# A change to a kernel

A Trainium2 kernel in raw Bass. Each change is traced through the code before it is run; then its result is given, and at the end why.

## The inputs

The reference program's inputs, by name, type and shape:

~~~text
x: float32 [128, 64, 1024]
itok_B_8_3872: int32 [128]
L0_cond_log_dt: float32 [64]
L0_cond_C: float32 [64, 64, 2]
L0_cond_log_A_real: float32 [64, 64]
L0_cond_A_imag: float32 [64, 64]
L0_cond_D: float32 [64]
L0_ffn_route_w: float32 [8, 1024]
L0_ffn_A: float32 [8, 16, 1024]
L0_ffn_Bw: float32 [8, 1024, 16]
~~~

## The kernel

This version passes the check below. Parts that the changes do not touch are left out, as marked.

~~~python
import concourse.bass as bass
import numpy as np
from concourse import mybir
from contextlib import ExitStack
F32 = mybir.dt.float32
F32R = mybir.dt.float32r
I32 = mybir.dt.int32
ALU = mybir.AluOpType
ACT = mybir.ActivationFunctionType
AX = mybir.AxisListType
P = 128
ROUND = 12582912.0
TURN = 6.283185
def conv_ffn_kernel(nc, x, lens, log_dt, Cw, log_A_real, A_imag, D, route_w, Aw, Bw, out):
    B, H, L = x.shape
    N = A_imag.shape[1]
    E, R, _ = Aw.shape
    ER = E * R
    NB = L // P
    NE = NB // 2
    Q = 2 * P
    NS = NE - 1
    NW = ER + E
# ... lines 24 to 28 left out
    with ctx:
# ... lines 30 to 33 left out
        def sem(name):
            return ctx.enter_context(nc.semaphore(name))
        ident = sb("ident", [P, P])
# ... lines 37 to 39 left out
        quarter = sb("quarter", [P, 1])
# ... lines 41 to 48 left out
        A_rev = sb("A_rev", [P, NB, P])
        route_rev = sb("route_rev", [E, NB, P])
        B_nat = sb("B_nat", [P, NB, ER])
        Wt = sb("Wt", [P, NB, NW])
# ... lines 53 to 57 left out
        V, VH, VL, RHO = range(4)
        LR, M0, M1, BR, CK = range(5)
        pack1 = sb("pack1", [H, 4, 2, N])
        pack2 = sb("pack2", [H, 5, 2, N])
        tab1 = sb("tab1", [P, 4, H])
        tab2 = sb("tab2", [P, 5, H])
        FIRST = 4
        RHO_PARTS = [(0, 2 * FIRST), (2 * FIRST, H - 2 * FIRST)]
# ... lines 66 to 76 left out
        em1 = sb("em1", [H, N])
# ... lines 78 to 80 left out
        err = sb("err", [H, N])
        turns_of = sb("turns_of", [H, 2, N])
        Lm1 = sb("Lm1", [H, 2, N])
        Lre = sb("Lre", [H, N])
        prod = sb("prod", [H, 2, 2, N])
        cprod = sb("cprod", [H, 2, 2, N])
        Craw = sb("Craw", [H, 2, N])
        CA = sb("CA", [H, 2, N])
        warm = sb("warm", [P, 1])
        phase = sb("phase", [H, 2, N])
        rr = sb("rr", [H, 2 * N])
        er = sb("er", [H, 2 * N])
        sine = sb("sine", [H, 2, N])
        sine_half = sb("sine_half", [H, 2, N])
        cm1 = sb("cm1", [H, 2, N])
# ... lines 96 to 121 left out
        Shi = [sb(f"Shi{s}", [P, NS * P], F32R) for s in range(2)]
        Slo = [sb(f"Slo{s}", [P, NS * P], F32R) for s in range(2)]
        Y = sb("Y", [P, 2, NE, P])
# ... lines 125 to 132 left out
        psX = [bank("psXe"), bank("psXo")]
        psY = [bank("psYe"), bank("psYo")]
        psS = bank("psS")
        psZ = bank("psZ")
        psO = [bank("psO0"), bank("psO1")]
# ... lines 138 to 143 left out
        in_D = sem("in_D")
# ... lines 145 to 147 left out
        pad_done = sem("pad_done")
        consts = sem("consts")
        cols_set = sem("cols_set")
        zero_row = sem("zero_row")
# ... lines 152 to 157 stand in the diff
        den_set = sem("den_set")
        rden_set = sem("rden_set")
        ca_set = sem("ca_set")
        g_set = sem("g_set")
        tabs_turned = sem("tabs_turned")
        tab_done = sem("tab_done")
        rho_done = sem("rho_done")
        mag_done = sem("mag_done")
# ... lines 166 to 171 stand in the diff
        blo_set = sem("blo_set")
        x_in = [sem(f"x_in{s}") for s in range(4)]
        k_out = [sem(f"k_out{s}") for s in range(2)]
        t_in = [sem(f"t_in{s}") for s in range(2)]
# ... lines 176 to 190 left out
        b_mm = sem("b_mm")
# ... lines 192 to 208 left out
        y_mm = sem("y_mm")
        y_masked = sem("y_masked")
# ... lines 211 to 236 left out
        EDGES = list(range(0, H + 1, FIRST))
        parts = [Part(k, EDGES[k], EDGES[k + 1]) for k in range(len(EDGES) - 1)]
# ... lines 239 to 243 left out
        def is_head(h, *numbers):
            return h.n in numbers
        def exponents(eng, start, n):
            heads = slice(start, start + n)
            eng.tensor_tensor(rho16[:, heads, :],
                              tab1[:, RHO, heads].rearrange("p (h a) -> p h a", a=1).to_broadcast([P, n, G16]),
                              grid16[:, :].rearrange("p (a g) -> p a g", a=1).to_broadcast([P, n, G16]),
# ... lines 251 to 258 stand in the diff
        def run_steps(step):
            for i in range(1, H + 1):
                step(lambda d, i=i: Head(i + d))
        def col(t, h):
# ... lines 263 to 266 left out
        def _(sp):
# ... lines 268 to 288 left out
            def store_half(h, j):
                need(sp, added, h.n * 2 + j + 1)
                half = slice(j * 512, (j + 1) * 512)
                sp.dma_start(bass.AP(out.tensor, h.n * L + j * 512, [[H * L, P], [1, 512]]),
                             ost[h.s2][:, half]).then_inc(o_out[h.s2], 16)
# ... lines 294 to 324 left out
        def _(pool):
            pool.memset(zeros[:, :], 0.0).then_inc(zero_row, 1)
            pool.memset(Dcol[:, :], 0.0).then_inc(zero_row, 1)
            pool.memset(ident[:, :], 0.0).then_inc(consts, 1)
# ... lines 329 to 346 left out
            ar, Ai = exps[:, 0:N], A_im[:, :]
            C_parts = C_nat[:, :, :].rearrange("h n c -> h c n")
            def over(t):
                return t.rearrange("h (a n) -> h a n", a=1).to_broadcast([H, 2, N])
            pool.wait_ge(in_par, 32)
            pool.tensor_tensor(sq[:, 1, :], Ai, Ai, ALU.mult).then_inc(g_set, 1)
            pool.tensor_tensor(cprod[:, 1, :, :], C_parts, over(Ai), ALU.mult).then_inc(g_set, 1)
            pool.wait_ge(exps_set, 1)
            pool.tensor_tensor(sq[:, 0, :], ar, ar, ALU.mult).then_inc(g_set, 1)
            pool.wait_ge(g_set, 3)
            pool.tensor_tensor(den[:, :], sq[:, 0, :], sq[:, 1, :], ALU.add).then_inc(den_set, 1)
            pool.tensor_tensor(cprod[:, 0, :, :], C_parts, over(ar), ALU.mult).then_inc(g_set, 1)
# ... lines 359 to 364 stand in the diff
            pool.wait_ge(g_set, 6)
            pool.wait_ge(tab_done, 1)
            def angle_steps(part):
                need(pool, turns_done, part.k * 4)
                need(pool, frac2_done, part.k * 2)
                for t, table in ((step_h, VH), (step_t, V), (step_l, VL)):
                    pool.tensor_tensor(t[:, 0:part.n, :],
                                       tab1[:, table, part.heads].rearrange("p (h a) -> p h a", a=1)
                                       .to_broadcast([P, part.n, G16]),
                                       grid16[:, :].rearrange("p (a g) -> p a g", a=1)
                                       .to_broadcast([P, part.n, G16]), ALU.mult).then_inc(steps_done, 1)
            def turn_parts(part):
# ... lines 377 to 379 left out
                pool.tensor_tensor(frac1[:, :, 0:part.n, :], whole[:, :, 0:part.n, :],
                                   turns_h[:, :, 0:part.n, :], ALU.subtract).then_inc(frac1_done, 1)
            def weigh(part):
                need(pool, wave_done, part.k + 1)
                pool.wait_ge(mag_done, 4 if part.k > 1 else 2)
                for table, half, size in ((coarse, 0, COARSE), (fine, 0, FINE), (fine, 1, FINE)):
                    pool.tensor_tensor(table[:, half, part.heads, :], wave[:, size, 0:part.n, :],
                                       mag[:, size, part.heads, :], ALU.mult).then_inc(weighed, 1)
            def g_table(h):
                need(pool, mirrored, 4 * sum(part.start <= h.n for part in parts))
                need(pool, grev_done, h.n)
                wide = [P, 2, G16, G16]
                pool.tensor_tensor(
                    both[:, :, :, :],
                    coarse[:, :, h.n, :].rearrange("p t (a b) -> p t a b", b=1).to_broadcast(wide),
                    fine[:, :, h.n, :].rearrange("p t (a b) -> p t a b", a=1).to_broadcast(wide),
                    ALU.mult).then_inc(both_done, 1)
                need(pool, both_done, h.n + 1)
                need(pool, b_mm, h.n - 1)
                need(pool, ghi_done, h.n - 1)
                need(pool, glo_done, h.n - 1)
                pool.tensor_tensor(Grev[h.s2][:, :], both[:, 0, :, :].rearrange("p a b -> p (a b)"),
                                   both[:, 1, :, :].rearrange("p a b -> p (a b)"), ALU.add).then_inc(grev_done, 1)
            def g_lo(h):
                need(pool, ghi_done, h.n + 1)
                need(pool, y_mm, (h.n - 3) * 2)
                pool.tensor_tensor(Glo[h.s4][:, :], Grev[h.s2][:, :], Ghi[h.s4][:, :].bitcast(F32),
                                   ALU.subtract).then_inc(glo_done, 1)
            def x_lo(h):
                need(pool, xeven_done, h.n + 1)
                need(pool, y_mm, (h.n - 1) * 2)
                pool.tensor_tensor(Xlo[h.s2][:, 0, :], xeven[:, :], Xhi[h.s2][:, 0, :].bitcast(F32),
                                   ALU.subtract).then_inc(xlo_even, 1)
            def s_lo(h):
                need(pool, shi_done, h.n + 1)
                need(pool, y_mm, (h.n - 1) * 2)
                pool.tensor_tensor(Slo[h.s2][:, :], Sf[h.s2][:, :], Shi[h.s2][:, :].bitcast(F32),
                                   ALU.subtract).then_inc(slo_done, 1)
            def step(head):
# ... lines 419 to 422 left out
                if part_at(head(4)):
                    weigh(part_at(head(4)))
                if head(3).there and not is_head(head(0), 1):
                    g_table(head(3))
                if head(0).there:
# ... lines 428 to 459 stand in the diff
        def _(act):
# ... lines 461 to 467 stand in the diff
                need(act, whole_done, part.k)
                for size, scale in ((COARSE, float(G16)), (FINE, 1.0)):
                    act.activation(turns_h[:, size, 0:part.n, :], step_h[:, 0:part.n, :], ACT.Identity,
                                   scale=scale, bias=quarter[:, :]).then_inc(turns_done, 1)
                    act.activation(turns_t[:, size, 0:part.n, :], step_t[:, 0:part.n, :], ACT.Identity,
                                   scale=scale, bias=quarter[:, :]).then_inc(turns_done, 1)
            def sines(part):
                need(act, frac_done, part.k + 1)
                need(act, weighed, part.k * 3)
                act.activation(wave[:, :, 0:part.n, :], fraction[:, :, 0:part.n, :], ACT.Sin,
                               scale=TURN).then_inc(wave_done, 1)
            def magnitudes(heads):
                act.activation(mag[:, COARSE, heads, :], rho16[:, heads, :], ACT.Exp,
                               scale=float(G16)).then_inc(mag_done, 1)
                act.activation(mag[:, FINE, heads, :], rho16[:, heads, :], ACT.Exp).then_inc(mag_done, 1)
            def mirror(part):
                need(act, weighed, part.k * 3 + 3)
                top, low = slice(0, N), slice(N, P)
                for table, to, half, fr, scale in ((coarse, low, 1, top, 1.0), (coarse, top, 1, low, -1.0),
                                                   (fine, low, 0, top, 1.0), (fine, top, 1, low, 1.0)):
                    act.activation(table[to, half, part.heads, :], table[fr, half if table is fine else 0, part.heads, :],
                                   ACT.Copy, scale=scale).then_inc(mirrored, 1)
            def g_hi(h):
                need(act, grev_done, h.n + 1)
                need(act, y_mm, (h.n - 3) * 2)
                act.activation(Ghi[h.s4][:, :], Grev[h.s2][:, :], ACT.Copy).then_inc(ghi_done, 1)
            def m_matrix(h):
                need(act, b_mm, h.n - 1)
                for j, table in enumerate((M0, M1)):
# ... lines 497 to 508 stand in the diff
                need(act, kraw_done, h.n * 2 + 2)
                need(act, k_turned, h.n - 1)
                act.activation(kcol[h.s2][:, 0, :, 0:1], kraw[h.s2][:, :].rearrange("p (j a) -> p j a", a=1),
                               ACT.Copy).then_inc(khi_done, 1)
                need(act, khi_done, h.n + 1)
                for j in range(2):
                    act.activation(kcol[h.s2][:, 1, j, 0:1], kcol[h.s2][:, 0, j, 0:1].bitcast(F32), ACT.Identity,
                                   scale=-1.0, bias=kraw[h.s2][:, j:j + 1]).then_inc(klo_done, 1)
            def x_hi(h, j):
                need(act, xt_done, h.n * 2 + j + 1)
                need(act, y_mm, (h.n - 1) * 2)
                act.activation(eo(Xhi[h.s2], j), psX[j][:, :], ACT.Copy).then_inc(xhi_done, 1)
            def x_even(h):
                need(act, xlo_even, h.n)
                act.activation(xeven[:, :], psX[0][:, :], ACT.Copy).then_inc(xeven_done, 1)
# ... lines 524 to 527 left out
            def first_state(h):
# ... lines 529 to 531 left out
                act.activation(Sf[h.s2][:, 0:P], psS[:, 0:P], ACT.Copy).then_inc(s0_copied, 1)
            def s_hi(h):
                need(act, s_carried, h.n * 2 + 2)
                need(act, y_mm, (h.n - 1) * 2)
                act.activation(Shi[h.s2][:, :], Sf[h.s2][:, :], ACT.Copy).then_inc(shi_done, 1)
            def w_hi(h):
                need(act, wh_turned, h.n + 1)
                need(act, up_mm, (h.n - 1) * 2)
                act.activation(whi[h.s2][:, :], psWh, ACT.Copy).then_inc(whi_done, 1)
            def step(head):
                if head(-2).there:
                    store(head(-2))
                if head(0).there:
                    first_state(head(0))
                if head(3).there:
                    m_matrix(head(3))
                if head(1).there:
# ... lines 549 to 554 stand in the diff
                    s_hi(head(0))
                if head(1).there:
                    x_even(head(1))
                if head(3).there and not is_head(head(0), 1):
                    g_hi(head(3))
                if part_at(head(7)):
                    turns(part_at(head(7)))
                if part_at(head(4)):
# ... lines 563 to 569 stand in the diff
                    magnitudes(slice(2 * FIRST, H))
                if part_at(head(5)):
# ... lines 572 to 627 stand in the diff
            count = [0]
            def link(ins, but=0):
                count[0] += 1
                ins.then_inc(v_set, 1)
                dve.wait_ge(v_set, count[0] - but)
            TS, TT, STT = dve.tensor_scalar, dve.tensor_tensor, dve.scalar_tensor_tensor
            LOG2E, LN2_HI, LN2_LO = 1.4426950408889634, 0.693359375, -2.12194440e-4
            TAYLOR = (1 / 720, 1 / 120, 1 / 24, 1 / 6, 0.5, 1.0)
            def horner(p, r, c):
                return STT(p, p, c, r, ALU.add, ALU.mult)
            v, k, r, p, t = (ex[:, j, 0:N + 1] for j in range(5))
            dve.memset(quarter[0:N, :], -0.25).then_inc(cols_set, 1)
            dve.memset(quarter[N:P, :], 0.0).then_inc(cols_set, 1)
# ... lines 641 to 649 left out
            link(horner(p, r, TAYLOR[0]))
            link(horner(p, r, TAYLOR[1]), 1)
            link(TS(t.bitcast(I32), k, 127.0, None, ALU.add), 1)
            link(horner(p, r, TAYLOR[2]), 1)
            link(TS(t.bitcast(I32), t.bitcast(I32), 23, None, ALU.logical_shift_left), 1)
            for c in TAYLOR[3:]:
                link(horner(p, r, c))
            STT(exps[:, :], p, 1.0, t, ALU.add, ALU.mult).then_inc(exps_set, 1)
# ... lines 658 to 663 stand in the diff
            inv = 1.0 / (2.0 * np.pi)
# ... lines 665 to 675 stand in the diff
            link(TT(w2[:, :], w[:, :], w1, ALU.subtract), 1)
            link(TS(k, k, ROUND, None, ALU.subtract), 1)
            link(TS(err[:, :], w1, c1, None, ALU.mult), 1)
            link(STT(r, k, -LN2_HI, v, ALU.mult, ALU.add), 1)
# ... lines 680 to 685 stand in the diff
            link(STT(err[:, :], w2[:, :], -c1, err[:, :], ALU.mult, ALU.add), 1)
# ... lines 687 to 697 stand in the diff
            link(TS(turns_of[:, :, :], turns_of[:, :, :], ROUND, None, ALU.subtract), 1)
            link(horner(p, r, TAYLOR[5]), 1)
# ... lines 700 to 705 stand in the diff
            TS(phase[:, :, :], phase[:, :, :], 0.5, -0.5, ALU.min, ALU.max).then_inc(phases_done, 1)
            dve.wait_ge(v_set, count[0])
            link(STT(er[:, :], p, 1.0, t, ALU.add, ALU.mult), 1)
            e1, e256 = er[:, 0:N], er[:, N:2 * N]
            dve.wait_ge(den_set, 1)
            dve.reciprocal(rden[:, :], den[:, :]).then_inc(rden_set, 1)
            dve.wait_ge(rden_set, 1)
# ... lines 713 to 720 stand in the diff
                dve.tensor_scalar(whole[:, :, 0:part.n, :], turns_t[:, :, 0:part.n, :], ROUND, ROUND,
                                  ALU.add, ALU.subtract).then_inc(whole_done, 1)
            def fractions(part):
                need(dve, frac1_done, part.k + 1)
                need(dve, frac_done, part.k)
                for size, scale in ((COARSE, float(G16)), (FINE, 1.0)):
                    dve.scalar_tensor_tensor(frac2[:, size, 0:part.n, :], step_l[:, 0:part.n, :], scale,
                                             frac1[:, size, 0:part.n, :], ALU.mult, ALU.add).then_inc(frac2_done, 1)
# ... lines 729 to 733 left out
            def x_lo(h):
                need(dve, xhi_done, h.n * 2 + 2)
                need(dve, y_mm, (h.n - 1) * 2)
                dve.tensor_tensor(eo(Xlo[h.s2], 1), psX[1][:, :], eo(Xhi[h.s2], 1).bitcast(F32),
                                  ALU.subtract).then_inc(xlo_odd, 1)
            def largest(h):
                need(dve, z_mm, h.n + 1)
                need(dve, gate_done, h.n)
                dve.reduce_max(top[:, :], psZ[:, 0:E], axis=AX.X).then_inc(top_done, 1)
# ... lines 743 to 746 left out
            def first_best(h):
                need(dve, rank_done, h.n + 1)
                dve.reduce_max(best[:, :], rank, axis=AX.X).then_inc(best_done, 1)
# ... lines 750 to 773 left out
            def turn_k(h):
                need(dve, klo_done, h.n * 2 + 2)
                need(dve, k_out[h.s2], h.half * 32)
                dve.transpose(krow[h.s2][:, :, :, :].rearrange("p t j w -> p (t j w)"),
                              kcol[h.s2][:, :, :, :].rearrange("p t j w -> p (t j w)").bitcast(F32)).then_inc(k_turned, 1)
            def b_lo(h):
                need(dve, bhi_done, h.n + 1)
                need(dve, s_mm, h.n - 1)
                dve.tensor_tensor(Blo[h.s2][:, :, :], psB[:, :, 0:P], Bhi[h.s2][:, :, :].bitcast(F32),
                                  ALU.subtract).then_inc(blo_done, 1)
            def w_lo(h):
                need(dve, whi_done, h.n + 1)
                need(dve, up_mm, (h.n - 1) * 2)
                dve.tensor_tensor(wlo[h.s2][:, :], psWh, whi[h.s2][:, :].bitcast(F32),
                                  ALU.subtract).then_inc(wlo_done, 1)
            def cut(h, j):
                need(dve, y_mm, h.n * 2 + j + 1)
                need(dve, z_mm, h.n)
                dve.tensor_tensor(Y[:, j, :, :].rearrange("p a b -> p (a b)"), psY[j][:, :],
                                  mask[:, j, :, :].rearrange("p a b -> p (a b)"),
                                  ALU.mult).then_inc(y_masked, 1)
            def add(h, j):
# ... lines 796 to 798 left out
                half = slice(j * 512, (j + 1) * 512)
                dve.tensor_tensor(ost[h.s2][:, half], psO[j][:, :], xt[h.s4][:, half],
                                  ALU.add).then_inc(added, 1)
            def step(head):
# ... lines 803 to 820 left out
                if head(-1).there:
                    add(head(-1), 0)
                    add(head(-1), 1)
                if part_at(head(7)):
                    whole_turns(part_at(head(7)))
                if part_at(head(6)):
# ... lines 827 to 857 stand in the diff
                       ALU.is_gt).then_inc(mask_done, 1)
# ... lines 859 to 883 stand in the diff
            clamp(parts[1])
            run_steps(step)
        @block.tensor
        def _(pe):
            def three(dst, pairs, first, last):
                n = 3 * len(pairs)
                i = 0
                for (ah, al), (bh, bl) in pairs:
                    for a, b in ((ah, bh), (ah, bl), (al, bh)):
                        mm = pe.matmul(dst, a, b, start=first and i == 0, stop=last and i == n - 1,
                                       skip_group_check=True)
                        i += 1
                return mm
            def turn_x(h, j):
                need(pe, x_in[h.s4], h.quarter * 16 + 16)
                need(pe, *((xlo_odd, h.n) if j else (xeven_done, h.n)))
                for c in range(NE):
                    at = (2 * c + j) * P
                    last = pe.transpose(psX[j][:, c * P:(c + 1) * P], xt[h.s4][:, at:at + P], ident[:, :])
# ... lines 903 to 908 stand in the diff
                        last = pe.matmul(psZ[:, 0:NW], Y[:, j, c, :], Wt[:, 2 * c + j, :],
                                         start=(j == 0 and c == 0), stop=(j == 1 and c == NE - 1),
                                         skip_group_check=True)
                last.then_inc(z_mm, 1)
            def bring(h):
                need(pe, xhi_done, h.n * 2 + 2)
                need(pe, xlo_even, h.n + 1)
                need(pe, xlo_odd, h.n + 1)
                need(pe, bhi_done, h.n + 1)
# ... lines 918 to 924 stand in the diff
                       for j in range(2)], True, True).then_inc(s_mm, 1)
            def inputs(h):
                need(pe, added, (h.n - 3) * 2 - 1)
# ... lines 928 to 930 left out
                for j in range(2):
                    last = pe.matmul(psB[:, j, :], Grev[h.s2][:, j * P:(j + 1) * P],
                                     Mx[h.s2][:, :], start=True, stop=True, skip_group_check=True)
                last.then_inc(b_mm, 1)
            def within(h, j):
# ... lines 936 to 953 stand in the diff
                pe.transpose(psWh, wh[:, :], ident[:, :]).then_inc(wh_turned, 1)
            def up(h, ahead):
                need(pe, whi_done, h.n + 1)
                need(pe, wlo_done, h.n + 1)
                if ahead.there:
                    need(pe, blo_done, ahead.n + 1)
                for j in range(2):
                    need(pe, added, h.n * 2 - 1 + j)
                    half = slice(j * 512, (j + 1) * 512)
# ... lines 963 to 965 left out
            def step(head):
# ... lines 967 to 973 left out
                if head(-1).there:
                    project(head(-1))
                if head(0).there:
                    within(head(0), 0)
                    within(head(0), 1)
                if head(-1).there:
                    turn_wh(head(-1))
                if head(0).there:
# ... lines 982 to 1006 stand in the diff
                cols = slice((c % 4) * P, (c % 4 + 1) * P)
# ... lines 1008 to 1025 stand in the diff
def kernel(**inputs):
    import numpy as _np
    import concourse.bacc as _bacc
    from concourse import mybir as _mybir
# ... lines 1030 to 1041 left out
~~~

## The check

Each version is built for the chip and then run in the instruction-level simulator with its race detector on. The run must end, and the outputs must be finite and agree with the reference within bounds. A version can fail by a data race, a semaphore race, a deadlock, NaN or inf, wrong values, a read of memory that it has not written, or a refusal by the build. The simulator fills memory that was never written with NaN and refuses most reads of bytes that still belong to an earlier tile. The race detector takes semaphore waits and drains, with what follows from them, as order. Queue order serves between TensorE's matmuls and transposes, except in the row-tile case below; on another engine it does not order a compute instruction's write after an earlier compute instruction's read, whatever the distance. It also counts as data races, when nothing orders them, two engines on one PSUM bank and 32-partition quadrant, reads included; two matmuls from different row tiles of one tiling mode into one bank and quadrant; and two Pool instructions in which different Q7 cores both read or both write the same 16 partitions, the cores being counted from each operand's start partition. A wait on an engine's compute instruction covers its earlier compute instructions. Most reads of SBUF or PSUM bytes last written under another tensor's name are refused, padding included.

## Change 1, to the kernel above

~~~diff
--- before.py
+++ after.py
@@ -152,6 +152,9 @@
         v_set = sem("v_set")
         phases_done = sem("phases_done")
         sines_done = sem("sines_done")
+        rho_packed = sem("rho_packed")
+        rho_turned = sem("rho_turned")
+        rho_tab = sem("rho_tab")
         pack1_done = sem("pack1_done")
         pack2_done = sem("pack2_done")
         exps_set = sem("exps_set")
@@ -166,6 +169,7 @@
         mask_done = sem("mask_done")
         rev_done = sem("rev_done")
         w_turned = sem("w_turned")
+        route_turned = sem("route_turned")
         w_done = sem("w_done")
         b_turned = sem("b_turned")
         bhi_set = sem("bhi_set")
@@ -251,8 +255,7 @@
                               ALU.mult).then_inc(rho_done, 1)
         def weights():
             return [(Wt[:, 0:4, E:NW], psZ[:, :].rearrange("p (c w) -> p c w", w=P)),
-                    (Wt[:, 4:8, E:NW], psO[1][:, :].rearrange("p (c w) -> p c w", w=P)),
-                    (Wt[:, :, 0:E], psS[:, 0:NB * E].rearrange("p (c w) -> p c w", w=E))]
+                    (Wt[:, 4:8, E:NW], psO[1][:, :].rearrange("p (c w) -> p c w", w=P))]
         def need(eng, s, count):
             if count > 0:
                 eng.wait_ge(s, count)
@@ -359,6 +362,8 @@
             pool.wait_ge(g_set, 4)
             pool.tensor_tensor(Craw[:, 0, :], cprod[:, 0, 0, :], cprod[:, 1, 1, :], ALU.subtract).then_inc(g_set, 1)
             pool.tensor_tensor(Craw[:, 1, :], cprod[:, 0, 1, :], cprod[:, 1, 0, :], ALU.add).then_inc(g_set, 1)
+            pool.wait_ge(rho_tab, 1)
+            exponents(pool, *RHO_PARTS[0])
             pool.wait_ge(in_A, 16)
             pool.tensor_copy(A_rev[:, :, :],
                              A_nat[:, :].rearrange("p (c l) -> p c l", l=P)[:, :, ::-1]).then_inc(rev_done, 1)
@@ -428,32 +433,31 @@
                     s_lo(head(0))
                 if head(1).there:
                     x_lo(head(1))
-                if head(3).there and is_head(head(0), 1):
+                if is_head(head(0), 1):
+                    g_lo(head(1))
+                    weigh(parts[1])
                     g_table(head(3))
+                    g_lo(head(2))
                 if head(3).there:
                     g_lo(head(3))
             first = [Head(n) for n in range(4)]
-            exponents(pool, *RHO_PARTS[0])
             angle_steps(parts[0])
-            x_lo(first[0])
             turn_parts(parts[0])
             pool.wait_ge(rden_set, 2)
             pool.tensor_tensor(CA[:, :, :], Craw[:, :, :], over(rden[:, :]), ALU.mult).then_inc(ca_set, 1)
             pool.wait_ge(mag_done, 2)
             weigh(parts[0])
             g_table(first[0])
+            x_lo(first[0])
             g_table(first[1])
             g_lo(first[0])
             g_table(first[2])
             angle_steps(parts[1])
-            g_lo(first[1])
             s_lo(first[0])
             x_lo(first[1])
+            g_lo(first[1])
+            g_table(first[3])
             turn_parts(parts[1])
-            g_table(first[3])
-            g_lo(first[2])
-            weigh(parts[1])
-            g_lo(first[3])
             angle_steps(parts[2])
             run_steps(step)
         @block.scalar
@@ -461,7 +465,7 @@
             with nc.allow_non_contiguous_dma(reason="64 numbers"):
                 act.dma_start(logs[:, N:N + 1], log_dt.rearrange("(h a) -> h a", a=1)).then_inc(in_logs, 16)
             act.wait_ge(cols_set, 4)
-            act.activation(warm[:, :], quarter[:, :], ACT.Sin)
+            act.activation(warm[:, :], quarter[:, :], ACT.Exp)
             def turns(part):
                 need(act, steps_done, part.k * 3 + 3)
                 need(act, frac1_done, part.k)
@@ -497,12 +501,14 @@
                     act.activation(Mx[h.s2][:, j * N:(j + 1) * N], twin[:, j * N:(j + 1) * N], ACT.Copy,
                                    scale=col(tab2[:, table, :], h)).then_inc(mx_done, 1)
                 act.activation(Mx[h.s2][:, P:P + 1], col(tab2[:, CK, :], h), ACT.Copy).then_inc(mx_done, 1)
-            def b_hi(h):
+            def k_raw(h):
                 need(act, b_mm, h.n + 1)
                 need(act, klo_done, (h.n - 1) * 2)
                 act.activation(kraw[h.s2][:, 0:1], psB[:, 0, P:P + 1], ACT.Copy).then_inc(kraw_done, 1)
                 act.activation(kraw[h.s2][:, 1:2], psB[:, 1, P:P + 1], ACT.Identity,
                                bias=Dcol[:, h.n:h.n + 1]).then_inc(kraw_done, 1)
+            def b_hi(h):
+                need(act, b_mm, h.n + 1)
                 need(act, s_mm, h.n - 1)
                 act.activation(Bhi[h.s2][:, :, :], psB[:, :, 0:P], ACT.Copy).then_inc(bhi_done, 1)
             def k_split(h):
@@ -549,6 +555,7 @@
                     x_hi(head(1), 0)
                     x_hi(head(1), 1)
                 if head(2).there:
+                    k_raw(head(2))
                     b_hi(head(2))
                     k_split(head(2))
                 if head(0).there:
@@ -563,7 +570,10 @@
                     mirror(part_at(head(4)))
                 if head(-1).there:
                     w_hi(head(-1))
-                if head(3).there and is_head(head(0), 1):
+                if is_head(head(0), 1):
+                    g_hi(head(1))
+                    mirror(parts[1])
+                    g_hi(head(2))
                     g_hi(head(3))
                 if is_head(head(0), 2):
                     act.wait_ge(rho_done, 2)
@@ -572,56 +582,62 @@
                     sines(part_at(head(5)))
             first = [Head(n) for n in range(4)]
             x_hi(first[0], 0)
+            act.wait_ge(rho_turned, 1)
+            act.activation(tab1[:, RHO, :], psS[:, 0:H], ACT.Copy).then_inc(rho_tab, 1)
             x_hi(first[0], 1)
+            act.wait_ge(rho_done, 1)
+            magnitudes(slice(0, 2 * FIRST))
+            act.activation(warm[:, :], quarter[:, :], ACT.Sin)
+            act.wait_ge(tabs_turned, 1)
+            act.activation(tab1[:, 0:RHO, :], psY[0][:, 0:RHO * H].rearrange("p (t h) -> p t h", h=H),
+                           ACT.Copy).then_inc(tab_done, 1)
+            turns(parts[0])
+            act.wait_ge(phases_done, 1)
+            act.activation(sine[:, :, :], phase[:, :, :], ACT.Sin, scale=TURN).then_inc(sines_done, 1)
+            act.activation(sine_half[:, :, :], phase[:, :, :], ACT.Sin, scale=TURN / 2).then_inc(sines_done, 1)
+            sines(parts[0])
             x_even(first[0])
+            mirror(parts[0])
             act.wait_ge(in_rw, 16)
             act.activation(route_rev[:, :, :], route_nat[:, :].rearrange("p (c l) -> p c l", l=P)[:, :, ::-1],
                            ACT.Copy).then_inc(rev_done, 1)
-            act.wait_ge(tabs_turned, 1)
-            act.activation(tab1[:, :, :], psY[0][:, 0:4 * H].rearrange("p (t h) -> p t h", h=H),
-                           ACT.Copy).then_inc(tab_done, 1)
-            act.wait_ge(phases_done, 1)
-            act.activation(sine[:, :, :], phase[:, :, :], ACT.Sin, scale=TURN).then_inc(sines_done, 1)
-            act.activation(sine_half[:, :, :], phase[:, :, :], ACT.Sin, scale=TURN / 2).then_inc(sines_done, 1)
-            turns(parts[0])
-            act.wait_ge(rho_done, 1)
-            magnitudes(slice(0, 2 * FIRST))
-            sines(parts[0])
-            for dst, src in weights():
-                act.wait_ge(w_turned, 1)
-                act.activation(dst, src, ACT.Copy).then_inc(w_done, 1)
-            mirror(parts[0])
             act.wait_ge(tabs_turned, 2)
             act.activation(tab2[:, :, :], psX[0][:, 0:5 * H].rearrange("p (t h) -> p t h", h=H),
                            ACT.Copy).then_inc(tab_done, 1)
             act.wait_ge(tab_done, 2)
             m_matrix(first[0])
+            m_matrix(first[1])
+            act.wait_ge(in_D, 16)
+            k_raw(first[0])
+            k_split(first[0])
+            b_hi(first[0])
+            act.wait_ge(route_turned, 1)
+            act.activation(Wt[:, :, 0:E], psS[:, 0:NB * E].rearrange("p (c w) -> p c w", w=E),
+                           ACT.Copy).then_inc(w_done, 1)
             for j in range(2):
                 act.wait_ge(b_turned, j + 1)
                 act.activation(Bw_hi[:, j * 512:(j + 1) * 512], psY[j][:, :],
                                ACT.Copy).then_inc(bhi_set, 1)
-            act.wait_ge(in_D, 16)
-            b_hi(first[0])
-            k_split(first[0])
             g_hi(first[0])
-            m_matrix(first[1])
             first_state(first[0])
             x_hi(first[1], 0)
             x_hi(first[1], 1)
+            x_even(first[1])
+            k_raw(first[1])
             b_hi(first[1])
+            s_hi(first[0])
             k_split(first[1])
-            s_hi(first[0])
+            m_matrix(first[2])
             g_hi(first[1])
-            x_even(first[1])
-            turns(parts[1])
-            m_matrix(first[2])
+            for dst, src in weights():
+                act.wait_ge(w_turned, 1)
+                act.activation(dst, src, ACT.Copy).then_inc(w_done, 1)
+            k_raw(first[2])
             b_hi(first[2])
             k_split(first[2])
-            g_hi(first[2])
+            turns(parts[1])
+            m_matrix(first[3])
             sines(parts[1])
-            m_matrix(first[3])
-            g_hi(first[3])
-            mirror(parts[1])
             run_steps(step)
         @block.vector
         def _(dve):
@@ -658,6 +674,9 @@
             dve.wait_ge(exps_set, 1)
             dve.wait_ge(in_par, 32)
             ar, dt, Ai = exps[:, 0:N], exps[:, N:N + 1], A_im[:, :]
+            def over(t):
+                return t.rearrange("h (a n) -> h a n", a=1).to_broadcast([H, 2, N])
+            TS(pack1[:, RHO, :, :], over(ar), dt, -1.0, ALU.mult, ALU.mult).then_inc(rho_packed, 1)
             link(TS(rr[:, 0:N], ar, dt, -1.0, ALU.mult, ALU.mult), 1)
             link(TS(w[:, :], Ai, dt, None, ALU.mult))
             v, k, r, p, t = (ex[:, j, :] for j in range(5))
@@ -665,11 +684,11 @@
             c1 = float(np.round(inv * 2**14) / 2**14)
             c2 = float(np.round((inv - c1) * 2**27) / 2**27)
             c3 = float(inv - c1 - c2)
-            V0, VH0, VL0, rho = (pack1[:, j, 0, :] for j in (V, VH, VL, RHO))
+            V0, VH0, VL0 = (pack1[:, j, 0, :] for j in (V, VH, VL))
             w1, v1 = w12[:, :].bitcast(F32), v12[:, :].bitcast(F32)
             scales = (1.0, float(Q))
             link(TS(rr[:, N:2 * N], rr[:, 0:N], float(Q), None, ALU.mult), 1)
-            link(TS(V0, w[:, :], inv, None, ALU.mult), 1)
+            link(TS(pack1[:, V, :, :], over(w[:, :]), inv, None, ALU.mult), 1)
             link(TS(v, rr[:, :], 88.0, -87.0, ALU.min, ALU.max), 1)
             link(dve.tensor_copy(w12[:, :], w[:, :]), 1)
             link(TS(k, v, LOG2E, ROUND, ALU.mult, ALU.add), 1)
@@ -680,6 +699,7 @@
             link(dve.tensor_copy(v12[:, :], V0), 1)
             link(STT(r, k, -LN2_LO, r, ALU.mult, ALU.add), 1)
             link(TT(err[:, :], v1, err[:, :], ALU.subtract), 1)
+            link(dve.tensor_copy(pack1[:, VH, :, :], over(v1)), 1)
             link(TS(p, r, 1.0 / 5040, None, ALU.mult), 1)
             link(STT(err[:, :], w1, -c2, err[:, :], ALU.mult, ALU.add), 1)
             link(horner(p, r, TAYLOR[0]), 1)
@@ -687,11 +707,9 @@
             link(horner(p, r, TAYLOR[1]), 1)
             link(STT(err[:, :], w2[:, :], -c2, err[:, :], ALU.mult, ALU.add), 1)
             link(horner(p, r, TAYLOR[2]), 1)
-            link(STT(VL0, w1, -c3, err[:, :], ALU.mult, ALU.add), 1)
-            link(dve.tensor_copy(VH0, v1), 1)
-            link(dve.tensor_copy(rho, rr[:, 0:N]), 1)
-            link(horner(p, r, TAYLOR[3]))
-            dve.tensor_copy(pack1[:, :, 1, :], pack1[:, :, 0, :]).then_inc(pack1_done, 1)
+            dve.wait_ge(v_set, count[0])
+            STT(pack1[:, VL, :, :], over(w1), -c3, over(err[:, :]), ALU.mult, ALU.add).then_inc(pack1_done, 1)
+            link(horner(p, r, TAYLOR[3]), 1)
             for j, e in enumerate(scales):
                 link(TS(turns_of[:, j, :], V0, e, ROUND, ALU.mult, ALU.add), 1)
             link(horner(p, r, TAYLOR[4]), 1)
@@ -700,6 +718,7 @@
             for j, e in enumerate(scales):
                 link(STT(phase[:, j, :], VH0, e, turns_of[:, j, :], ALU.mult, ALU.subtract), 1)
             link(TS(t.bitcast(I32), k, 127.0, None, ALU.add), 1)
+            dve.wait_ge(pack1_done, 1)
             for j, e in enumerate(scales):
                 link(STT(phase[:, j, :], VL0, -e, phase[:, j, :], ALU.mult, ALU.add), 1)
             link(TS(t.bitcast(I32), t.bitcast(I32), 23, None, ALU.logical_shift_left), 1)
@@ -713,8 +732,6 @@
             TS(rden[:, :], rden[:, :], -2.0, None, ALU.mult).then_inc(rden_set, 1)
             dve.wait_ge(consts, 9)
             dve.wait_ge(tab_done, 1)
-            def over(t):
-                return t.rearrange("h (a n) -> h a n", a=1).to_broadcast([H, 2, N])
             def whole_turns(part):
                 need(dve, turns_done, part.k * 4 + 4)
                 need(dve, frac1_done, part.k)
@@ -827,31 +844,30 @@
                     fractions(part_at(head(6)))
                     clamp(part_at(head(6)))
             first = [Head(n) for n in range(4)]
+            whole_turns(parts[0])
             dve.wait_ge(v_set, count[0])
             dve.wait_ge(sines_done, 2)
             link(TT(Lm1[:, 1, :], e1, sine[:, 0, :], ALU.mult), 1)
             link(STT(cm1[:, :, :], sine_half[:, :, :], -2.0, sine_half[:, :, :], ALU.mult, ALU.mult), 1)
-            link(TT(pack2[:, BR, 0, :], sine[:, 1, :], e256, ALU.mult), 1)
-            link(TT(em1[:, :], e1, cm1[:, 0, :], ALU.mult), 1)
-            whole_turns(parts[0])
-            link(STT(pack2[:, LR, 0, :], cm1[:, 1, :], 1.0, e256, ALU.add, ALU.mult), 1)
-            link(STT(Lm1[:, 0, :], e1, -1.0, em1[:, :], ALU.add, ALU.add), 1)
             fractions(parts[0])
+            link(TT(em1[:, :], e1, cm1[:, 0, :], ALU.mult))
             clamp(parts[0])
+            link(STT(Lm1[:, 0, :], e1, -1.0, em1[:, :], ALU.add, ALU.add))
+            link(STT(pack2[:, LR, :, :], over(cm1[:, 1, :]), 1.0, over(e256), ALU.add, ALU.mult), 1)
             dve.wait_ge(ca_set, 1)
             link(TT(prod[:, 1, :, :], CA[:, :, :], over(Lm1[:, 1, :]), ALU.mult), 1)
+            link(TT(prod[:, 0, :, :], CA[:, :, :], over(Lm1[:, 0, :]), ALU.mult), 1)
             link(TS(Lre[:, :], Lm1[:, 0, :], 1.0, None, ALU.add), 1)
-            link(TT(prod[:, 0, :, :], CA[:, :, :], over(Lm1[:, 0, :]), ALU.mult))
             link(TT(pack2[:, CK, 0, :], prod[:, 0, 0, :], prod[:, 1, 1, :], ALU.subtract), 1)
-            link(TT(pack2[:, CK, 1, :], prod[:, 0, 1, :], prod[:, 1, 0, :], ALU.add))
-            link(dve.tensor_copy(pack2[:, LR, 1, :], pack2[:, LR, 0, :]), 1)
-            link(TS(pack2[:, BR, 1, :], pack2[:, BR, 0, :], -1.0, None, ALU.mult), 1)
-            link(TT(prod[:, 0, :, :], pack2[:, CK, :, :], over(Lre[:, :]), ALU.mult), 1)
-            link(TT(prod[:, 1, :, :], pack2[:, CK, :, :], over(Lm1[:, 1, :]), ALU.mult))
-            link(TT(pack2[:, M0, 0, :], prod[:, 0, 0, :], prod[:, 1, 1, :], ALU.subtract), 1)
-            link(TT(pack2[:, M1, 0, :], prod[:, 0, 1, :], prod[:, 1, 0, :], ALU.add))
-            dve.tensor_copy(pack2[:, M0, 1, :], pack2[:, M1, 0, :]).then_inc(pack2_done, 1)
-            TS(pack2[:, M1, 1, :], pack2[:, M0, 0, :], -1.0, None, ALU.mult).then_inc(pack2_done, 1)
+            link(TT(pack2[:, CK, 1, :], prod[:, 0, 1, :], prod[:, 1, 0, :], ALU.add), 1)
+            link(TT(pack2[:, BR, 0, :], sine[:, 1, :], e256, ALU.mult), 1)
+            link(STT(pack2[:, BR, 1, :], sine[:, 1, :], -1.0, e256, ALU.mult, ALU.mult), 1)
+            link(TT(cprod[:, 0, :, :], pack2[:, CK, :, :], over(Lre[:, :]), ALU.mult), 1)
+            link(TT(cprod[:, 1, :, :], pack2[:, CK, :, :], over(Lm1[:, 1, :]), ALU.mult))
+            for table, half, a, b, op in ((M0, 0, (0, 0), (1, 1), ALU.subtract), (M1, 0, (0, 1), (1, 0), ALU.add),
+                                          (M0, 1, (0, 1), (1, 0), ALU.add), (M1, 1, (1, 1), (0, 0), ALU.subtract)):
+                TT(pack2[:, table, half, :], cprod[:, a[0], a[1], :], cprod[:, b[0], b[1], :],
+                   op).then_inc(pack2_done, 1)
             def masks(start, stop):
                 for c in range(start, stop):
                     TS(mask[:, c % 2, c // 2, :], lens_f[:, :], posn[:, c:c + 1], None,
@@ -859,25 +875,24 @@
             x_lo(first[0])
             dve.wait_ge(in_len, 16)
             link(dve.tensor_copy(lens_f[:, :], lens_i[:, :]))
-            dve.wait_ge(tab_done, 1)
-            exponents(dve, *RHO_PARTS[1])
+            masks(0, 3)
+            turn_k(first[0])
+            b_lo(first[0])
+            dve.wait_ge(tab_done, 2)
             for j in range(2):
                 dve.wait_ge(bhi_set, j + 1)
                 TT(Bw_lo[:, j * 512:(j + 1) * 512], psY[j][:, :],
                    Bw_hi[:, j * 512:(j + 1) * 512].bitcast(F32), ALU.subtract).then_inc(blo_set, 1)
-            turn_k(first[0])
-            b_lo(first[0])
-            masks(0, 4)
-            dve.wait_ge(tab_done, 2)
             carry(first[0])
             x_lo(first[1])
+            b_lo(first[1])
             turn_k(first[1])
-            b_lo(first[1])
-            masks(4, NB)
+            exponents(dve, *RHO_PARTS[1])
+            masks(3, NB)
             whole_turns(parts[1])
             dve.wait_ge(mask_done, NB)
+            b_lo(first[2])
             turn_k(first[2])
-            b_lo(first[2])
             cut(first[0], 0)
             cut(first[0], 1)
             fractions(parts[1])
@@ -903,6 +918,8 @@
                 last.then_inc(xt_done, 1)
             def project(h):
                 need(pe, wlo_done, h.n)
+                if is_head(h, 0):
+                    pe.wait_ge(w_done, 3)
                 for j in range(2):
                     need(pe, y_masked, h.n * 2 + j + 1)
                     for c in range(NE):
@@ -918,7 +935,7 @@
                 need(pe, blo_done, h.n + 1)
                 need(pe, s_carried, h.n * 2)
                 if is_head(h, 0):
-                    pe.wait_ge(w_done, 3)
+                    pe.wait_ge(w_done, 1)
                 w = NS * P
                 three(psS[:, 0:w],
                       [((Bhi[h.s2][:, j, :], Blo[h.s2][:, j, :]), (Xhi[h.s2][:, j, 0:w], Xlo[h.s2][:, j, 0:w]))
@@ -936,18 +953,26 @@
                 need(pe, t_in[h.s2], h.half * 16 + 16)
                 K = [(T[h.s4][:, 0, j * P:(j + 1) * P], T[h.s4][:, 1, j * P:(j + 1) * P]) for j in (1, 0)]
                 X = [(Xhi[h.s2][:, j, :], Xlo[h.s2][:, j, :]) for j in range(2)]
+                need(pe, y_masked, h.n * 2 - 1 + j)
+                products = [(K[0], X[j])] + [(K[1], X[0])] * j
                 if is_head(h, 0):
-                    pe.wait_ge(blo_set, j + 1)
-                need(pe, y_masked, h.n * 2 - 1 + j)
-                three(psY[j][:, :], [(K[0], X[j])] + [(K[1], X[0])] * j, True, False)
+                    for part, opens in ((slice(0, P), True), (slice(P, 512), False)):
+                        last = three(psY[j][:, part], [(t, (xh[:, part], xl[:, part])) for t, (xh, xl) in products],
+                                     opens, True)
+                    last.then_inc(y_mm, 1)
+                else:
+                    three(psY[j][:, :], products, True, False)
             def from_states(h):
                 need(pe, shi_done, h.n + 1)
                 need(pe, slo_done, h.n + 1)
                 need(pe, glo_done, h.n + 1)
                 for j in range(2):
                     G = tuple(g[h.s4][:, (1 - j) * P:(2 - j) * P] for g in (Ghi, Glo))
-                    three(psY[j][:, P:512], [(G, (Shi[h.s2][:, :], Slo[h.s2][:, :]))],
-                          False, True).then_inc(y_mm, 1)
+                    S = (Shi[h.s2][:, :], Slo[h.s2][:, :])
+                    if is_head(h, 0):
+                        three(psY[j][:, P:512], [(G, S)], True, False)
+                    else:
+                        three(psY[j][:, P:512], [(G, S)], False, True).then_inc(y_mm, 1)
             def turn_wh(h):
                 need(pe, wh_done, h.n + 1)
                 need(pe, wlo_done, h.n)
@@ -982,25 +1007,29 @@
                     from_states(head(0))
                 if head(-1).there:
                     up(head(-1), head(2))
-            def turn_tables(pack, bank_, n):
-                for t in range(n):
-                    last = pe.transpose(bank_[:, t * H:(t + 1) * H],
+            def turn_tables(pack, tables, bank_):
+                for i, t in enumerate(tables):
+                    last = pe.transpose(bank_[:, i * H:(i + 1) * H],
                                         pack[:, t, :, :].rearrange("h a n -> h (a n)"), ident[0:H, 0:H])
-                last.then_inc(tabs_turned, 1)
+                return last
+            def keep_warm(bank_, n):
+                for _ in range(n):
+                    pe.matmul(bank_[:, 0:P], ident[:, :], ident[:, :], start=True, stop=True, skip_group_check=True)
             first = [Head(n) for n in range(3)]
             pe.wait_ge(consts, 9)
             turn_x(first[0], 0)
+            pe.wait_ge(rho_packed, 1)
+            turn_tables(pack1, [RHO], psS).then_inc(rho_turned, 1)
             turn_x(first[0], 1)
             pe.wait_ge(pack1_done, 1)
-            turn_tables(pack1, psY[0], 4)
-            pe.wait_ge(rev_done, 2)
+            turn_tables(pack1, [V, VH, VL], psY[0]).then_inc(tabs_turned, 1)
+            pe.wait_ge(rev_done, 1)
             for c in range(NB):
                 cols = slice((c % 4) * P, (c % 4 + 1) * P)
-                pe.transpose((psO[1] if c // 4 else psZ)[:, cols], A_rev[:, c, :], ident[:, :])
-            for c in range(NB):
-                last = pe.transpose(psS[:, c * E:(c + 1) * E], route_rev[:, c, :],
-                                    ident[0:E, 0:E])
+                last = pe.transpose((psO[1] if c // 4 else psZ)[:, cols], A_rev[:, c, :], ident[:, :])
             last.then_inc(w_turned, 1)
+            pe.wait_ge(rho_tab, 1)
+            keep_warm(psS, 2)
             pe.wait_ge(in_B, 16 * E)
             pe.wait_ge(tab_done, 1)
             for c in range(NB):
@@ -1008,18 +1037,28 @@
                 last = pe.transpose(psY[c // 4][:, cols], B_nat[:, c, :], ident[:, :])
                 if c % 4 == 3:
                     last.then_inc(b_turned, 1)
-            pe.wait_ge(pack2_done, 2)
+            pe.wait_ge(pack2_done, 4)
             pe.wait_ge(xeven_done, 1)
-            turn_tables(pack2, psX[0], 5)
+            turn_tables(pack2, [LR, M0, M1, BR, CK], psX[0]).then_inc(tabs_turned, 1)
+            pe.wait_ge(rev_done, 2)
+            for c in range(NB):
+                last = pe.transpose(psS[:, c * E:(c + 1) * E], route_rev[:, c, :],
+                                    ident[0:E, 0:E])
+            last.then_inc(route_turned, 1)
+            keep_warm(psO[0], 3)
             inputs(first[0])
+            pe.wait_ge(w_done, 1)
+            keep_warm(psS, 2)
             bring(first[0])
             turn_x(first[1], 0)
             turn_x(first[1], 1)
             inputs(first[1])
+            pe.wait_ge(blo_set, 2)
+            keep_warm(psY[0], 8)
+            from_states(first[0])
             within(first[0], 0)
             within(first[0], 1)
             inputs(first[2])
-            from_states(first[0])
             run_steps(step)
 _INS = ['x', 'itok_B_8_3872', 'L0_cond_log_dt', 'L0_cond_C', 'L0_cond_log_A_real', 'L0_cond_A_imag',
         'L0_cond_D', 'L0_ffn_route_w', 'L0_ffn_A', 'L0_ffn_Bw']
~~~

### Trace

1. The diff in order.
   - New semaphores rho_packed, rho_turned, rho_tab and route_turned; the psS entry leaves `weights()`.
   - Pool: the first `exponents` waits for `rho_tab`; x_lo, g_lo, g_table and weigh move, partly into the step with head(0)=1.
   - ScalarE: warm is written with Exp, then Sin; `b_hi` splits into `k_raw` and `b_hi`; RHO is copied from psS by itself; tab1[0:RHO] from psY[0]; route weights get their own copy; g_hi and mirror move.
   - VectorE: pack1 and pack2 are written through broadcasts; products use cprod; pack2_done reaches 4; the prologue is reordered.
   - TensorE: `w_done` waits move; head 0 uses psY[j] in a new order with split columns; keep_warm matmuls go to psS, psO[0] and psY[0].

2. RHO path. VectorE writes `pack1[:, RHO]` with `rho_packed`. PE waits for it, transposes into psS[:,0:H] and increments `rho_turned`. ScalarE waits and copies into tab1 with `rho_tab`. Pool waits for 1, and `exponents` raises rho_done to 1. VectorE's exponents come after `tab_done` 2, which ScalarE reaches only past its rho_done wait, so the two rho_done increments cannot swap. keep_warm(psS, 2) follows a PE wait on `rho_tab`, so the read of psS is over.

3. Can the warm writes collide? ScalarE's Exp write precedes `rho_tab`. Pool waits for that and raises rho_done, on which ScalarE waits before the Sin write. That chain covers the first write.

4. `pe.wait_ge(rev_done, 1)` guards A_rev, but ScalarE's route_rev increments the same semaphore. Could it be first? route_rev follows `mirror(parts[0])`, which waits for `weighed` 3. Pool issues weigh(parts[0]) after the A_rev copy, and the wait covers it. The first increment is always Pool's.

5. VectorE pack1. RHO and V are written before the VH and VL work. VH reads v12 after the links that cover its copy. Before VL, `dve.wait_ge(v_set, count[0])` covers err and all earlier linked writes, so `pack1_done` 1 means V, VH and VL are all there. The phase step waits for pack1_done before reading VL0.

6. VectorE pack2. CK0 reads prod halves 0 and 1; the Lre link leaves only Lre itself open. cprod0 follows CK1, BR0 and BR1, so both CK halves are complete. Pool read cprod for Craw before the increment of `ca_set` on which VectorE waited. The loop gives M0,0=c00-c11, M1,0=c01+c10, M0,1 the same sum and M1,1=c11-c00: the old four values. Increments total 4; PE waits for 4.

7. Prologue waits. Pool's first angle_steps needs tab_done 1; ScalarE makes it after rho_done 1, which Pool raised earlier. turns(0) gives turns_done 4, VectorE's whole_turns(0) gives frac1 its input, and fractions and clamp follow sines_done 2, which ScalarE issues before sines(0). No cycle. k_raw(0) needs b_mm 1 from inputs(0), whose printed operands come from g_table(0) and m_matrix(0); its own wait lines 928 to 930 are left out. k_split(0) comes before b_hi(0); VectorE runs turn_k(0) and then b_lo(0).

8. Later heads. g_table(2) needs b_mm 1, ghi_done 1 and glo_done 1; g_lo(0) precedes it. g_table(3) needs 2 of each; g_lo(1) precedes it and g_hi(1) comes before ScalarE's wait for b_mm 3. In the step with head(0)=1, Pool asks g_lo(2), weigh(1), g_table(4), g_lo(3), g_lo(4); ScalarE gives g_hi(2), mirror(1), g_hi(3), g_hi(4). g_table(4) needs ghi_done 3 and mirrored 8, both made before g_hi(4) waits. That closes.

9. w_done. ScalarE's first increment is the route copy, after `route_turned` 1; PE waits for 1 before keep_warm(psS, 2) and bring(0). The two large copies from psZ and psO[1] raise it to 3, and project(0) waits for 3 before writing psZ; up(0) follows on the PE. Wt is complete there.

10. psY reuse. PE waits for `blo_set` 2 before keep_warm(psY[0], 8) and from_states(0). VectorE's Bw_lo subtractions waited for both `bhi_set` counts, so ScalarE and VectorE are done with psY[0] and psY[1]. The removed blo_set waits in within are covered by this one.

11. Head 0 accumulation, by hand for j=0. from_states(0) runs first: `three(psY[j][:, P:512], [(G, S)], True, False)`. Its three matmuls cover columns 128 to 511; the first has start, the others add. The state term now stands there with bits set.
    within(0,0) has products=[(K[0],X[0])]. For slice(0,P), opens=True, so its first matmul has start=True on columns 0 to 127. Does this touch only those 128 columns? The Trainium skill's PSUM page says a first_mm matmul clears has_written over the whole 2 KiB bank on the quadrants it writes, not merely its own columns. The output has 128 partitions, so all four quadrants lose the bits of columns 0 to 511, data kept.
    For slice(P,512), opens=False. Its first matmul, without start, meets clear bits at 128 to 511 and overwrites the state term. The next two add to the fresh product only.

12. For j=1 the same: from_states puts its term in psY[1][:,128:512]; slice(0,128) has six matmuls, the first with start; slice(128,512) has six, the first overwriting. Nothing afterwards adds the states again: from_states(0) does not recur, since run_steps begins at head 1. `y_mm` reaches 2 and cut(0) reads only the within-block convolution for three of the four column groups in each half. All data are finite and written.

13. Heads from 1 on take the else branches: within opens the full 512 columns, from_states adds without start. They stay right. Does the loss show? Head 0's output feeds psZ through the mask and then the result. The state term carries all convolution history from earlier block pairs, not a rounding-sized correction, so it should exceed a numerical bound.

14. Weighing. The waits traced close, aside from the hidden inputs lines; no race or missing write appeared. The lost accumulation is certain on every schedule, since it rests on PE order alone and raises no error. The forecast is finite, wrong values for head 0.

Verdict before the run: it gives wrong values (chance of passing: 8 in 100).

### Result

The version failed with a data race.

~~~text
RaceCondition: Single-core race (core 0)
READ(cm1) without proper synchronization with prior op WRITE(cm1) which is DVE instruction #62, but this READ is only synchronized with DVE instructions through #61.
Prior Instruction I-4916 : DVE TensorScalarPtr wait:S[v_set]>=49 out=[dt.float32@cm1_set:[[128, 64], [1, 128]]] in=[dt.float32@sine_half_set:[[128, 64], [1, 128]], -2, dt.float32@sine_half_set:[[128, 64], [1, 128]]] op0=AluOpType.mult reverse0=False op1=AluOpType.mult reverse1=False apply_transpose=False is_tensor_scalar_addr=False is_scalar_tensor_tensor=True is_tensor_tensor_scan=False negate_second_output=False  update:S[v_set]++1
Current Instruction I-4921 : DVE TensorTensor out=[dt.float32@em1_set:[[64, 64], [1, 64]]] in=[dt.float32@er_set:[[128, 64], [1, 64]], dt.float32@cm1_set:[[128, 64], [1, 64]]] op=AluOpType.mult  update:S[v_set]++1
~~~

## Trying a fix

The message names VectorE: I-4916 writes `cm1`, and I-4921 reads it for `em1`, covered only through #61. `link(..., 1)` after the `cm1` write leaves exactly that write open. Formerly the `BR` link stood between and closed it. The change moved `BR` away; `fractions(parts[0])` stands there, but its waits are on other counts and its instructions increment no `v_set`. The repair must wait for `count[0]` before `em1`; placed after `fractions`, the wait keeps the new order. The other printed links hold. Step 11 names a separate fault: head 0's `slice(0, P)` opens with start after `from_states` and clears the whole bank's bits. The first start in `from_states` has already cleared columns 0 to 127, so neither slice should open.

~~~diff
--- before.py
+++ after.py
@@ -851,4 +851,5 @@
             link(STT(cm1[:, :, :], sine_half[:, :, :], -2.0, sine_half[:, :, :], ALU.mult, ALU.mult), 1)
             fractions(parts[0])
+            dve.wait_ge(v_set, count[0])
             link(TT(em1[:, :], e1, cm1[:, 0, :], ALU.mult))
             clamp(parts[0])
@@ -957,5 +958,5 @@
                 products = [(K[0], X[j])] + [(K[1], X[0])] * j
                 if is_head(h, 0):
-                    for part, opens in ((slice(0, P), True), (slice(P, 512), False)):
+                    for part, opens in ((slice(0, P), False), (slice(P, 512), False)):
                         last = three(psY[j][:, part], [(t, (xh[:, part], xl[:, part])) for t, (xh, xl) in products],
                                      opens, True)
~~~

The wait asks only for increments already issued, so it covers `cm1` and cannot deadlock. With no start in head 0's `within`, columns 0 to 127 have clear bits and are overwritten first, while columns 128 to 511 add to the state term. The risk is that the simulator clears less than a bank, leaving stale sums, or that the left-out waits of `inputs` hide another race in the reordered prologue. Chance of passing: 71 in 100.

The patched version passed the check.

The run confirms that the two hunks together pass; it was not run on a chip. The wait covers the `cm1` write and cures the race. It gives up only the overlap of `em1` with an unfinished `cm1`, and `fractions(parts[0])` still stands between them. The accumulation hunk keeps the state term and the new order. No run tested either hunk alone, so the wrong values that step 11 foretold were never seen.

## Why change 1 failed

The deciding rule comes from the check's text: waits and drains order a read, while queue order on VectorE does not. Before the change the wait of the moved `BR` link protected the `em1` read.

A second rule, which did not decide this run but bears on the fault of step 11, is from the Trainium skill's PSUM page: a start matmul clears the bits of the whole bank on the quadrants it writes, and a matmul without start adds where the bit is set and overwrites where it is clear. Before the change head 0's `within` opened all 512 columns and `from_states` added afterwards.

On a chip: the Trainium skill's VectorE page measures stale same-engine reads between consecutive operations, and says one intervening operation removes them. Two `frac2` operations stand between here, so likely only the checker objects; not run on a chip.

The trace in hindsight. What step 6 says holds, but it left the gap. It began at `prod` and the CK entries and skipped the hunk's first lines, the `cm1` and `em1` links. Step 7 mentioned `fractions` only for cycles, and step 14 then said that "no race or missing write appeared", which is false for a race. It was assumed that the reordered `but=1` chain still covered each reader. Subtracting 1 at the `cm1` line and asking which wait precedes `em1` shows the gap before any run, since the BR line that had supplied it is printed as removed.

The fault of step 11 is a second, separate one and follows from the PSUM page. Its effect on the outputs was not run, because the race came first. The patched version does not have it: neither slice of head 0's `within` opens with start.

To carry over. When a chain of waits that each leave the newest instruction open is reordered, recount for every reader which wait stands before it, because a moved line takes with it the wait that covered its predecessor.
